# A change to a kernel

A Trainium2 kernel in raw Bass. Each change is traced through the code before it is run; then its result is given, and at the end why.

## The inputs

From the reference program:

~~~python
kernel_name = 'mk_vit_tower_d1_tok_img256_r4_5ad12a'
~~~

The reference program's inputs, by name, type and shape:

~~~text
x: float32 [2, 64, 64, 64]
L0_tok_bases: float32 [64, 3]
L0_tok_W_spline: float32 [64, 192]
L0_tok_b_spline: float32 [64]
L0_tok_W_base: float32 [64, 64]
L0_tok_b_base: float32 [64]
L0_attn_g: float32 []
L0_attn_W_uv: float32 [64, 384]
L0_attn_b_uv: float32 [384]
L0_attn_gamma: float32 [2, 128]
L0_attn_beta: float32 [2, 128]
L0_attn_W_o: float32 [128, 64]
L0_attn_b_o: float32 [64]
L0_ffn_ln1_w: float32 [64]
L0_ffn_ln2_w: float32 [64]
L0_ffn_wq: float32 [64, 64]
L0_ffn_wk: float32 [32, 64]
L0_ffn_wv: float32 [32, 64]
L0_ffn_wo: float32 [64, 64]
L0_ffn_router_w: float32 [8, 64]
L0_ffn_w1: float32 [8, 170, 64]
L0_ffn_w2: float32 [8, 64, 170]
L0_ffn_w3: float32 [8, 170, 64]
~~~

## The kernel

This version passes the check below. Parts that the changes do not touch are left out, as marked.

~~~python
from contextlib import ExitStack
import numpy as np
import concourse.bass as bass
from concourse import mybir
F32 = mybir.dt.float32
F32R = mybir.dt.float32r
BF16 = mybir.dt.bfloat16
ALU = mybir.AluOpType
ACT = mybir.ActivationFunctionType
AX = mybir.AxisListType
P = 128
BATCH, SEQ, C = 2, 4096, 64
TILES = BATCH * SEQ // P
BT = SEQ // P
CH = 512
CT = CH // P
CHUNKS = SEQ // CH
GH = 128
NH, NKV, HD = 4, 2, 16
QKV = (NH + 2 * NKV) * HD
ROPED = (NH + NKV) * HD
Q_PARTS = (0, 0, 1, 0, 2, 1)
K_PARTS = (0, 1, 0, 2, 0, 1)
STACK = len(Q_PARTS) * HD
SHIFT = 3
VW = 32
NE, TOPK, EHID = 8, 2, 170
HIDDEN = NE * EHID
HM = -(-HIDDEN // P)
LN_EPS, RMS_EPS, NORM_EPS = 1e-5, 1e-6, 1e-5
def bcast(ap, axis, n):
    a = ap.unsqueeze(axis)
    shape = list(a.shape)
    shape[axis] = n
    return a.broadcast_to(shape)
class Chain:
    def __init__(self, eng, sem):
        self.eng, self.sem, self.n, self.base = eng, sem, 0, None
    def then(self, ins):
        ins.then_inc(self.sem, 1)
        self.n += 1
    def ready(self):
        self.eng.wait_ge(self.sem, self.n if self.base is None else self.base + self.n)
    def enter(self, base):
        self.outer, self.base, self.n = self.n, base, 0
    def leave(self, per, times):
        assert self.n == per, self.n
        self.base, self.n = None, self.outer + per * times
# ... lines 49 to 51 left out
    def sb(self, name, shape, dt=F32):
        return self.ctx.enter_context(self.nc.sbuf_tensor(f"{self.tag}.{name}", shape, dt))
# ... lines 54 to 57 left out
def token_embedding(nc, d, H, XC, scale):
# ... lines 59 to 61 left out
    with ExitStack() as ctx:
# ... lines 63 to 76 left out
        inv = m.sb("inv", [P, TILES])
# ... lines 78 to 88 left out
        dve_chain = m.sem("dve_chain")
# ... lines 90 to 188 left out
def gated_attention(nc, d, H, XC, scale, ident):
    PAIRS = BT // 2
    with ExitStack() as ctx:
# ... lines 192 to 216 left out
        pS = m.ps("pS", [P, 4, 512])
        pO = m.ps("pO", [P, 512])
# ... lines 219 to 222 left out
        pair_made = m.sem("pair_made")
        xT_ready = m.sem("xT_ready")
        xT_made = m.sem("xT_made")
# ... lines 226 to 239 left out
        dve_chain = m.sem("dve_chain")
# ... lines 241 to 334 left out
        def _(pool):
# ... lines 336 to 339 left out
            pool.tensor_tensor(H[:], H[:], bcast(bo[:], 1, TILES), ALU.add).then_inc(bo_added, 1)
            with pool.Fori(0, BATCH) as b:
                with pool.Fori(0, CHUNKS) as c:
# ... lines 343 to 350 left out
                    pool.tensor_tensor(klo[:, bass.ds(c * CH, CH)], k[:], hi.bitcast(F32),
                                       ALU.subtract).then_inc(k_made, 1)
                    chain.leave(2, 0)
        @block.vector
        def _(dve):
            chain = Chain(dve, dve_chain)
            for credit, many in ((vb_made, 1), (q_made, 1), (relu_made, 2), (gated_made, 1), (h_made, 1)):
                dve.sem_inc(credit, many)
# ... lines 359 to 363 left out
            with dve.Fori(0, BATCH) as b:
                with dve.Fori(0, CHUNKS) as c:
                    n = b * CHUNKS + c
                    chain.enter(n * 4 + 2)
                    tiles = bass.ds(b * BT + c * CT, CT)
# ... lines 369 to 372 left out
                    dve.tensor_tensor(pair[:, :, C:2 * C], xn[:], pair[:, :, 0:C],
                                      ALU.subtract).then_inc(pair_made, 1)
                    dve.wait_ge(xT_ready, n + 1)
                    dve.tensor_copy(xT[:], pT).then_inc(xT_made, 1)
                    dve.wait_ge(proj_ready, 3 * n + 3)
                    dve.wait_ge(uv_made, 2 * n + 1)
                    dve.tensor_tensor(vb[:], pV.rearrange("p (t c) -> p t c", c=GH), bcast(bv[:], 1, CT),
                                      ALU.add).then_inc(vb_made, 1)
# ... lines 381 to 386 left out
                    dve.tensor_tensor(qlo[:, bass.ds(c * CH, CH)], q[:], hi.bitcast(F32),
                                      ALU.subtract).then_inc(q_made, 1)
                    chain.leave(4, 0)
                with dve.Fori(0, CHUNKS) as qb:
# ... lines 391 to 399 left out
                    dve.scalar_tensor_tensor(out=gated[:], in0=pO[:], scalar=1.0 / GH,
                                             in1=uT[:, bass.ds(qb * CH, CH)], op0=ALU.mult,
                                             op1=ALU.mult).then_inc(gated_made, 1)
                    dve.wait_ge(y_ready, n + 1)
                    tiles = bass.ds(b * BT + qb * CT, CT)
                    dve.tensor_tensor(H[:, tiles, :], pY[:, 0:CT * C].rearrange("p (t c) -> p t c", c=C),
                                      H[:, tiles, :], ALU.add).then_inc(h_made, 1)
def normed_input(nc, H, XC, X2, inv_rms):
    with ExitStack() as ctx:
# ... lines 409 to 415 left out
        inv = m.sb("inv", [P, TILES])
# ... lines 417 to 419 left out
        dve_chain = m.sem("dve_chain")
# ... lines 421 to 427 left out
        def _(dve):
# ... lines 429 to 431 left out
            dve.tensor_scalar(shifted[:], var[:], LN_EPS, None, ALU.add).then_inc(shifted_made, 1)
            dve.wait_ge(root_made, 1)
            chain.then(dve.reciprocal(inv[:], root[:]))
            chain.ready()
            chain.then(dve.tensor_tensor(X2[:], XC[:], bcast(inv[:], 2, C), ALU.mult))
            chain.then(dve.tensor_tensor(ms[:], var[:], inv[:], ALU.mult))
            chain.ready()
            chain.then(dve.tensor_tensor(ms[:], ms[:], inv[:], ALU.mult))
            chain.ready()
            dve.tensor_scalar(shifted[:], ms[:], RMS_EPS, None, ALU.add).then_inc(shifted_made, 1)
            dve.wait_ge(root_made, 2)
# ... lines 443 to 448 stand in the diff
    with ExitStack() as ctx:
        m = Scope(nc, ctx, "ca")
        wraw = m.sb("wraw", [P, QKV])
        whi = m.sb("whi", [P, QKV], F32R)
        wlo = m.sb("wlo", [P, QKV], F32R)
        woraw = m.sb("woraw", [P, C])
# ... lines 455 to 457 left out
        cos = m.sb("cos", [P, BT, HD])
        sin = m.sb("sin", [P, BT, HD])
        hx = m.sb("hx", [P, CT, C])
        pair = m.sb("pair", [P, CT, 2 * C])
        xT = m.sb("xT", [P, CH], F32R)
        direct = m.sb("direct", [P, CT, NH + NKV, HD])
        turned = m.sb("turned", [P, CT, NH + NKV, HD])
        QK = m.sb("QK", [P, BT, ROPED])
        KS = m.sb("KS", [P, CT, NKV, STACK], BF16)
# ... lines 467 to 473 stand in the diff
        probs = m.sb("probs", [P, 2, NH, CH])
        peaks = m.sb("peaks", [P, CT, NH, CHUNKS])
        peak = m.sb("peak", [P, CT, NH])
        left = m.sb("left", [P, CT, NH])
        shift = m.sb("shift", [P, CT, NH, SHIFT + 1], BF16)
        oT = m.sb("oT", [P, CH])
        inv = m.sb("inv", [P, CT, NH])
        y = m.sb("y", [P, CT, C])
        ypair = m.sb("ypair", [P, CT, 2 * C])
        yT = m.sb("yT", [P, CH], F32R)
        pS = m.ps("pS", [P, 2, 512])
        pM = m.ps("pM", [P, 4, 512])
        pO = m.ps("pO", [P, 512])
        pX = m.ps("pX", [P, 512])
# ... lines 488 to 491 left out
        pair_made = m.sem("pair_made")
        xT_ready = m.sem("xT_ready")
        xT_made = m.sem("xT_made")
        qkv_ready = m.sem("qkv_ready")
        roped = m.sem("roped")
        v_made = m.sem("v_made")
        ks_made = m.sem("ks_made")
        kT_ready = m.sem("kT_ready")
        kT_made = m.sem("kT_made")
        qs_made = m.sem("qs_made")
        qT_ready = m.sem("qT_ready")
        qT_made = m.sem("qT_made")
        raw_ready = m.sem("raw_ready")
        raw_free = m.sem("raw_free")
        shift_made = m.sem("shift_made")
        shiftT_ready = m.sem("shiftT_ready")
        shiftT_made = m.sem("shiftT_made")
        vs_made = m.sem("vs_made")
        scores_ready = m.sem("scores_ready")
        probs_made = m.sem("probs_made")
        weighed = m.sem("weighed")
        o_copied = m.sem("o_copied")
        oT_ready = m.sem("oT_ready")
        y_made = m.sem("y_made")
        yT_ready = m.sem("yT_ready")
        yT_made = m.sem("yT_made")
        wo_ready = m.sem("wo_ready")
        x3_made = m.sem("x3_made")
        dve_chain = m.sem("dve_chain")
# ... lines 521 to 524 left out
        def _(sp):
            for half in (0, C):
                sp.dma_start(wraw[half:half + C, :], d["wqkv"]).then_inc(weights_in, 16)
                sp.dma_start(woraw[half:half + C, :], d["wo"]).then_inc(weights_in, 16)
                sp.dma_start(ln1[half:half + C, :], d["ln1_w"]).then_inc(weights_in, 16)
            sp.dma_start(cos[:], d["cos"]).then_inc(weights_in, 16)
            sp.dma_start(sin[:], d["sin"]).then_inc(weights_in, 16)
        @block.tensor
        def _(pe):
# ... lines 534 to 675 stand in the diff
                s0 = b * FULL
                with act.Fori(0, CHUNKS) as c:
                    n = b * CHUNKS + c
                    gated_wait(roped, n + 1)
# ... lines 680 to 724 stand in the diff
            def gated_wait(sem, value):
                pool.wait_ge(sem, value)
                pool.sem_inc(pool_gate, 1)
            def chained():
                chain.ready()
                if chain.base is not None:
                    pool.sem_inc(pool_gate, 1)
            def stack(src, out, res, parts, signal):
                def block_of(i):
                    return out[:, :, :, i * HD:(i + 1) * HD]
# ... lines 735 to 741 left out
                chain.then(pool.tensor_tensor(res, res, block_of(first[1]), ALU.subtract))
                chained()
# ... lines 744 to 746 left out
                        chain.then(pool.tensor_copy(block_of(i), block_of(first[k])))
                chained()
                pool.sem_inc(signal, 1)
            pool.memset(VA[:], 0.0).then_inc(fills_done, 1)
            pool.wait_ge(fills_done, 1)
            pool.memset(KT[STACK:STACK + SHIFT, :, :], 1.0).then_inc(fills_done, 1)
# ... lines 753 to 758 stand in the diff
                with pool.Fori(0, CHUNKS) as c:
# ... lines 760 to 795 stand in the diff
            chain.then(dve.tensor_scalar(wraw[:], wraw[:], ln1[:, 0:1], None, ALU.mult))
            chain.ready()
            split_weights(dve, chain, wraw[:], whi[:], wlo[:])
            split_weights(dve, chain, woraw[:], wohi[:], wolo[:])
            chain.ready()
            dve.sem_inc(split_done, 1)
            SPLITS = chain.n
            PREP = 6
            TAIL = 11
            def gated_wait(sem, value):
                dve.wait_ge(sem, value)
                dve.sem_inc(dve_gate, 1)
            def chained():
                chain.ready()
                dve.sem_inc(dve_gate, 1)
# ... lines 811 to 830 stand in the diff
                    half = HD // 2
                    for lo, hi in ((0, half), (half, 0)):
                        chain.then(dve.tensor_tensor(turned[:, :, :, lo:lo + half], qk[:, :, :, hi:hi + half],
                                                     bcast(sin[:, own, lo:lo + half], 2, NH + NKV), ALU.mult))
                    chained()
                    chain.then(dve.tensor_tensor(QK[:, own, :].rearrange("p t (h e) -> p t h e", e=HD),
# ... lines 837 to 845 stand in the diff
                        gated_wait(raw_ready, 2 * unit + (k + 1))
                        dve.tensor_reduce(peaks[:, t, 2 * k:2 * k + 2, at].rearrange("p h c -> p (h c)"),
                                          pM[:, 2 * k:2 * k + 2, 0:keys], AX.X, ALU.max).then_inc(raw_free, 1)
                def make_shift(qb):
                    gated_wait(raw_free, 2 * (s0 + before(qb + 1)) + 2)
                    chain.then(dve.tensor_reduce(peak[:], peaks[:, :, :, 0:qb + 1], AX.X, ALU.max, negate=True))
                    chained()
                    chain.then(dve.tensor_copy(shift[:, :, :, 0], peak[:]))
                    chained()
                    chain.then(dve.tensor_tensor(left[:], peak[:], shift[:, :, :, 0], ALU.subtract))
                    chained()
                    chain.then(dve.tensor_copy(shift[:, :, :, 1], left[:]))
                    chained()
                    chain.then(dve.tensor_tensor(left[:], left[:], shift[:, :, :, 1], ALU.subtract))
                    chained()
# ... lines 861 to 911 stand in the diff
        square = m.sb("square", [P, TILES, C])
        ms = m.sb("ms", [P, TILES])
        root = m.sb("root", [P, TILES])
        inv = m.sb("inv", [P, TILES])
        rraw = m.sb("rraw", [P, NE])
# ... lines 917 to 928 left out
        earlier = m.sb("earlier", [P, NE, NE])
# ... lines 930 to 936 left out
        pair_made = m.sem("pair_made")
        xT_ready = m.sem("xT_ready")
        xT_made = m.sem("xT_made")
# ... lines 940 to 944 left out
        dve_chain = m.sem("dve_chain")
# ... lines 946 to 949 left out
        def _(sp):
            for half in (0, C):
                sp.dma_start(rraw[half:half + C, :], d["router"]).then_inc(weights_in, 16)
                sp.dma_start(ln2[half:half + C, :], d["ln2_w"]).then_inc(weights_in, 16)
            sp.dma_start(earlier[:], d["earlier"]).then_inc(weights_in, 16)
        @block.scalar
        def _(act):
# ... lines 957 to 959 left out
            act.activation(prob[:], prob[:], ACT.Exp).then_inc(exp_made, 1)
        @block.tensor
        def _(pe):
            pe.wait_ge(split_done, 1)
            with pe.Fori(0, N) as n:
                pe.wait_ge(pair_made, n + 1)
                for t in range(CT):
                    last = pe.transpose(pT[:, t * P:(t + 1) * P], pair[:, t, :], ident[:])
                last.then_inc(xT_ready, 1)
                pe.wait_ge(xT_made, n + 1)
# ... lines 970 to 976 left out
        def _(pool):
            pool.sem_inc(fT_made, 1)
            with pool.Fori(0, N) as n:
                pool.wait_ge(xT_made, n + 1)
                pool.sem_inc(pool_gate, 1)
                pool.tensor_copy(fT[:, bass.ds(n * CH, CH)], xT[:].bitcast(F32)).then_inc(fT_made, 1)
        @block.vector
        def _(dve):
# ... lines 985 to 996 left out
            dve.tensor_scalar(ms[:], ms[:], 1.0 / C, RMS_EPS, ALU.mult, ALU.add).then_inc(ms_made, 1)
# ... lines 998 to 1000 left out
            before = chain.n
            with dve.Fori(0, N) as n:
                chain.enter(n * 2 + before)
                tiles = bass.ds(n * CT, CT)
# ... lines 1005 to 1008 left out
                dve.tensor_tensor(pair[:, :, C:2 * C], flat[:], pair[:, :, 0:C], ALU.subtract).then_inc(pair_made, 1)
                dve.wait_ge(xT_ready, n + 1)
                dve.wait_ge(fT_made, n + 1)
                dve.sem_inc(dve_gate, 1)
                dve.tensor_copy(xT[:], pT[:]).then_inc(xT_made, 1)
# ... lines 1014 to 1021 left out
            dve.tensor_tensor(prob[:], logits[:], bcast(top[:], 2, NE), ALU.subtract).then_inc(margin_made, 1)
# ... lines 1023 to 1052 left out
def hidden_blocks():
    out = []
    for m in range(HM):
        rows = min(P, HIDDEN - m * P)
        out.append((rows, m * P // EHID, (m * P + rows - 1) // EHID + 1))
    return out
def experts(nc, d, H, X3, fT, weight, out):
# ... lines 1060 to 1062 left out
    with ExitStack() as ctx:
# ... lines 1064 to 1092 left out
        dve_chain = m.sem("dve_chain")
# ... lines 1094 to 1097 left out
        def _(sp):
# ... lines 1099 to 1105 left out
            rows = out.rearrange("b (t p) c -> p (b t) c", p=P)
# ... lines 1107 to 1115 left out
        def _(pe):
            def gated_wait(sem, value):
                pe.wait_ge(sem, value)
                pe.sem_inc(pe_gate, 1)
# ... lines 1120 to 1122 left out
            with pe.Fori(0, N) as n:
                rhs = fT[:, bass.ds(n * CH, CH)]
                def project(k):
                    rows = blocks[k][0]
                    cols = slice(k * P, k * P + rows)
                    gated_wait(act1_made, n * HM + (k + 1))
                    for w in (w1hi, w1lo):
                        last = pe.matmul(pA[0:rows, k % 2, :], w[:, cols], rhs, start=w is w1hi, stop=w is w1lo)
                    last.then_inc(a_ready, 1)
                    gated_wait(hidden_made, n * HM + (k + 1))
                    for w in (w3hi, w3lo):
                        last = pe.matmul(pB[0:rows, k % 2, :], w[:, cols], rhs, start=w is w3hi, stop=w is w3lo)
                    last.then_inc(b_ready, 1)
                def reduce(k):
                    rows, e0, e1 = blocks[k]
# ... lines 1138 to 1154 left out
        def _(act):
            act.sem_inc(act1_made, 2)
            with act.Fori(0, N) as n:
                for k in range(HM):
                    rows = blocks[k][0]
# ... lines 1160 to 1163 left out
        def _(dve):
# ... lines 1165 to 1175 left out
            before = chain.n
            with dve.Fori(0, N) as n:
                chain.enter(n * CT + before)
                for k in range(HM):
                    rows = blocks[k][0]
# ... lines 1181 to 1198 left out
                tiles = bass.ds(n * CT, CT)
# ... lines 1200 to 1202 left out
def program(nc, d, out):
    with ExitStack() as ctx:
# ... lines 1205 to 1209 left out
        identb = m.sb("identb", [P, P], BF16)
        rawmasks = m.sb("rawmasks", [P, 2, P])
        masks = m.sb("masks", [P, 2, P], BF16)
# ... lines 1213 to 1233 left out
def down_blocks(w2):
    rows = np.ascontiguousarray(w2.transpose(0, 2, 1)).reshape(HIDDEN, C)
# ... lines 1236 to 1243 left out
def shape_constants():
# ... lines 1245 to 1249 left out
    row, col = np.arange(P)[:, None], np.arange(P)[None, :]
    masks = np.stack([np.where(row > col, np.float32(-1e30), np.float32(0)),
                      np.where(col > row, np.float32(-1e30), np.float32(0))], axis=1)
    tiled = [np.ascontiguousarray(t.reshape(BT, P, HD).transpose(1, 0, 2)) for t in (cos, sin)]
    earlier = np.tril(np.ones((NE, NE), np.float32), -1)
    return {"earlier": np.ascontiguousarray(np.broadcast_to(earlier, (P, NE, NE))), "cos": tiled[0], "sin": tiled[1], "masks": np.ascontiguousarray(masks.astype(np.float32))}
# ... lines 1256 to 1292 left out
~~~

## The check

Each version is built for the chip and then run in the instruction-level simulator with its race detector on. The run must end, and the outputs must be finite and agree with the reference within bounds. A version can fail by a data race, a semaphore race, a deadlock, NaN or inf, wrong values, a read of memory that it has not written, or a refusal by the build. The simulator fills memory that was never written with NaN and refuses most reads of bytes that still belong to an earlier tile.

## Change 1, to the kernel above

~~~diff
--- before.py
+++ after.py
@@ -443,6 +443,7 @@
             chain.then(dve.reciprocal(inv_rms[:], root[:]))
             chain.ready()
 def causal_attention(nc, d, X2, inv_rms, ident, identb, masks):
+    LASTQ = CHUNKS - 1
     FULL = CHUNKS * (CHUNKS + 1) // 2 * CT
     def before(qb):
         return 2 * qb * (qb + 1)
@@ -467,7 +468,7 @@
         QS = m.sb("QS", [P, 2, CT, NH, STACK], BF16)
         rest = m.sb("rest", [P, CT, NH, HD])
         KT = m.sb("KT", [STACK + SHIFT, NKV, SEQ], BF16)
-        QT = m.sb("QT", [STACK + SHIFT, 2, NH, CH], BF16)
+        QT = m.sb("QT", [STACK + SHIFT, 3, NH, CH], BF16)
         VA = m.sb("VA", [P, BT, NKV, VW])
         VS = m.sb("VS", [P, CT, NKV, VW])
         zeros = m.sb("zeros", [P, CH], BF16)
@@ -534,142 +535,187 @@
             def gated_wait(sem, value):
                 pe.wait_ge(sem, value)
                 pe.sem_inc(pe_gate, 1)
-            pe.sem_inc(qT_ready, 2)
+            pe.sem_inc(qT_ready, 4)
             pe.sem_inc(weighed, CT)
+            pe.sem_inc(xT_ready, 1)
+            pe.sem_inc(qkv_ready, 1)
             pe.wait_ge(weights_in, 128)
             pe.wait_ge(split_done, 1)
             pe.wait_ge(fills_done, 3)
             with pe.Fori(0, BATCH) as b:
                 s0 = b * FULL
-                with pe.Fori(0, CHUNKS) as c:
-                    n = b * CHUNKS + c
-                    pe.wait_ge(pair_made, n + 1)
+                def turn_rows(n):
+                    gated_wait(pair_made, n + 1)
+                    gated_wait(xT_made, n + 1)
                     for t in range(CT):
                         last = pe.transpose(pT[:, t * P:(t + 1) * P], pair[:, t, :], ident[:])
                     last.then_inc(xT_ready, 1)
-                    pe.wait_ge(xT_made, n + 1)
-                    pe.wait_ge(v_made, n + 1)
+                def project(n):
+                    gated_wait(xT_made, n + 2)
+                    gated_wait(v_made, n + 1)
                     for t in range(CT):
                         for w in (whi, wlo):
                             last = pe.matmul(pQ[:, t * QKV:(t + 1) * QKV], xT[:, t * P:(t + 1) * P], w[:],
                                              start=w is whi, stop=w is wlo)
                     last.then_inc(qkv_ready, 1)
-                    pe.wait_ge(ks_made, n + 1)
-                    pe.wait_ge(kT_made, n + 1)
+                def turn_keys(n):
+                    gated_wait(ks_made, n + 1)
+                    gated_wait(kT_made, n + 1)
                     for kv in range(NKV):
                         for t in range(CT):
                             col = (kv * CT + t) * P
                             last = pe.transpose(pK[0:STACK, col:col + P], KS[:, t, kv, :], identb[:])
                     last.then_inc(kT_ready, 1)
+                n0 = b * CHUNKS
+                turn_rows(n0)
+                project(n0)
+                with pe.Fori(1, CHUNKS) as c:
+                    turn_rows(n0 + c)
+                    project(n0 + c)
+                    turn_keys(n0 + c - 1)
+                turn_keys(n0 + LASTQ)
                 gated_wait(kT_made, (b + 1) * CHUNKS + 1)
                 gated_wait(v_made, (b + 1) * CHUNKS + 1)
-                def turn_queries(qb):
+                def turn_queries(qb, half):
                     n = b * CHUNKS + qb
                     gated_wait(qs_made, n + 1)
-                    gated_wait(raw_free, 2 * (s0 + before(qb)) + 2)
-                    bank = pM[:].bitcast(BF16)
-                    for h in range(NH):
+                    gated_wait(qT_made, 2 * n + half + 1)
+                    bank = pX[:].bitcast(BF16)
+                    for h in range(2):
                         for t in range(CT):
-                            col = ((h % 2) * CT + t) * P
-                            last = pe.transpose(bank[0:STACK, h // 2, col:col + P], QS[:, qb % 2, t, h, :], identb[:])
+                            col = (h * CT + t) * P
+                            last = pe.transpose(bank[0:STACK, col:col + P], QS[:, qb % 2, t, 2 * half + h, :],
+                                                identb[:])
                     last.then_inc(qT_ready, 1)
-                    gated_wait(qT_made, n + 1)
-                def raw_scores(qb, c, t, diag=False):
-                    unit = s0 + before(qb) + 4 * c + t
+                def turn_shift(qb, half):
+                    n = b * CHUNKS + qb
+                    gated_wait(shift_made, n + 1)
+                    gated_wait(shiftT_made, 2 * n + half + 1)
+                    bank = pX[:].bitcast(BF16)
+                    for h in range(2):
+                        for t in range(CT):
+                            col = (h * CT + t) * P
+                            last = pe.transpose(bank[STACK:STACK + SHIFT, col:col + P],
+                                                shift[:, t, 2 * half + h, 0:SHIFT], identb[:])
+                    last.then_inc(shiftT_ready, 1)
+                def raw_scores(qb, order, c, t, diag=False):
+                    unit = s0 + before(qb) + order
                     keys = (t + 1) * P if diag else CH
-                    at = c * CH if diag or isinstance(c, int) else None
                     for k in range(2):
                         gated_wait(raw_free, 2 * unit + (k + 1))
                         for h in (2 * k, 2 * k + 1):
-                            rhs = KT[0:STACK, h // 2, at:at + keys] if at is not None else \
+                            rhs = KT[0:STACK, h // 2, c * CH:c * CH + keys] if isinstance(c, int) else \
                                 KT[0:STACK, h // 2, bass.ds(c * CH, CH)]
-                            last = pe.matmul(pM[:, h, 0:keys], QT[0:STACK, qb % 2, h, t * P:(t + 1) * P], rhs,
+                            last = pe.matmul(pM[:, h, 0:keys], QT[0:STACK, qb % 3, h, t * P:(t + 1) * P], rhs,
                                              start=True, stop=not diag)
                             if diag:
                                 last = pe.matmul(pM[:, h, t * P:keys], identb[:], masks[:, 1, :],
                                                  start=False, stop=True)
                         last.then_inc(raw_ready, 1)
-                def scores(qb, c, t, heads, diag=False):
-                    step = s0 + before(qb) + 4 * c + t
+                def scores(qb, order, c, t, heads, diag=False):
+                    step = s0 + before(qb) + order
                     q0 = t * P if diag else 0
-                    static = diag or isinstance(c, int)
                     for h in heads:
-                        gated_wait(probs_made, 4 * step + (h + 1))
-                        lhsT = KT[:, h // 2, (4 * c + t) * P:(4 * c + t + 1) * P] if static else \
+                        gated_wait(probs_made, 4 * step + (h - 1 if qb == LASTQ else h + 1))
+                        out = pM[:, h, :] if qb == LASTQ else pS[:, h % 2, :]
+                        lhsT = KT[:, h // 2, (4 * c + t) * P:(4 * c + t + 1) * P] if isinstance(c, int) else \
                             KT[:, h // 2, bass.ds(c * CH + t * P, P)]
-                        last = pe.matmul(pS[:, h % 2, q0:CH], lhsT, QT[:, qb % 2, h, q0:CH],
-                                         start=True, stop=not diag)
+                        last = pe.matmul(out[:, q0:CH], lhsT, QT[:, qb % 3, h, q0:CH], start=True, stop=not diag)
                         if diag:
-                            last = pe.matmul(pS[:, h % 2, q0:q0 + P], identb[:], masks[:, 0, :],
-                                             start=False, stop=True)
+                            last = pe.matmul(out[:, q0:q0 + P], identb[:], masks[:, 0, :], start=False, stop=True)
                         last.then_inc(scores_ready, 1)
-                def weigh(qb, c, t, diag=False):
-                    step = s0 + before(qb) + 4 * c + t
-                    q0 = t * P if diag else 0
+                def weigh(qb, order, slot, q0=0):
+                    step = s0 + before(qb) + order
                     gated_wait(vs_made, step + 1)
                     gated_wait(probs_made, 4 * step + 6)
                     for h in range(NH):
-                        last = pe.matmul(pO[VW * h:VW * h + VW, q0:CH], VS[:, t, h // 2, :],
-                                         probs[:, t % 2, h, q0:CH], start=False, stop=False,
+                        last = pe.matmul(pO[VW * h:VW * h + VW, q0:CH], VS[:, slot, h // 2, :],
+                                         probs[:, slot % 2, h, q0:CH], start=False, stop=False,
                                          skip_group_check=True)
                     last.then_inc(weighed, 1)
-                turn_queries(0)
-                for t in range(CT):
-                    raw_scores(0, 0, t, diag=True)
-                for qb in range(CHUNKS):
-                    n = b * CHUNKS + qb
-                    ahead = qb + 1 < CHUNKS
-                    if qb == 0:
-                        turn_shift(pe, gated_wait, pM, shift, identb, shift_made, shiftT_ready, n)
-                    gated_wait(shiftT_made, n + 1)
-                    if ahead:
-                        turn_queries(qb + 1)
-                    gated_wait(o_copied, n + 1)
-                    pe.matmul(pO[:], zeros[:, 0:P], zeros[:], start=True, stop=False, skip_group_check=True)
-                    if qb:
-                        with pe.Fori(0, qb) as c:
-                            for t in range(CT):
-                                scores(qb, c, t, (0, 1))
-                                if t:
-                                    weigh(qb, c, t - 1)
-                                scores(qb, c, t, (2, 3))
-                                if ahead:
-                                    raw_scores(qb + 1, c, t)
-                            weigh(qb, c, CT - 1)
-                    for t in range(CT):
-                        scores(qb, qb, t, (0, 1), diag=True)
-                        if t:
-                            weigh(qb, qb, t - 1, diag=True)
-                        scores(qb, qb, t, (2, 3), diag=True)
-                        if ahead:
-                            raw_scores(qb + 1, qb, t)
-                    weigh(qb, qb, CT - 1, diag=True)
-                    if ahead:
-                        for t in range(CT):
-                            raw_scores(qb + 1, qb + 1, t, diag=True)
-                    gated_wait(o_copied, n + 2)
-                    gated_wait(x3_made, n + 1)
+                def turn_output(qb):
+                    gated_wait(o_copied, b * CHUNKS + qb + 2)
                     for t in range(CT):
                         last = pe.transpose(pX[:, t * P:(t + 1) * P], oT[:, t * P:(t + 1) * P], ident[:])
                     last.then_inc(oT_ready, 1)
-                    if ahead:
-                        turn_shift(pe, gated_wait, pM, shift, identb, shift_made, shiftT_ready, n + 1)
-                    gated_wait(y_made, n + 1)
+                def turn_y(qb):
+                    gated_wait(y_made, b * CHUNKS + qb + 1)
                     for t in range(CT):
                         last = pe.transpose(pX[:, t * P:(t + 1) * P], ypair[:, t, :], ident[:])
                     last.then_inc(yT_ready, 1)
-                    gated_wait(yT_made, n + 1)
+                def project_y(qb):
+                    gated_wait(yT_made, b * CHUNKS + qb + 1)
                     for t in range(CT):
                         for w in (wohi, wolo):
                             last = pe.matmul(pX[:, t * C:(t + 1) * C], yT[:, t * P:(t + 1) * P], w[:],
                                              start=w is wohi, stop=w is wolo)
                     last.then_inc(wo_ready, 1)
+                for qb in (0, 1):
+                    for half in range(2):
+                        turn_queries(qb, half)
+                gated_wait(qT_made, 2 * (b * CHUNKS) + 5)
+                for t in range(CT):
+                    raw_scores(0, t, 0, t, diag=True)
+                for qb in range(CHUNKS):
+                    n = b * CHUNKS + qb
+                    ahead = qb + 1 < CHUNKS
+                    side = [(raw_scores, (qb + 1, t, qb + 1, t, True)) for t in range(CT)] + \
+                        [(raw_scores, (qb + 1, CT + t, qb, t)) for t in range(CT)] if ahead else []
+                    def maxima_work(units):
+                        for f, args in side[:units]:
+                            f(*args)
+                        del side[:units]
+                    if not ahead:
+                        gated_wait(raw_free, 2 * (s0 + FULL) + 2)
+                    else:
+                        gated_wait(qT_made, 2 * n + 5)
+                    maxima_work(1)
+                    gated_wait(x3_made, n + (qb == 0))
+                    turn_shift(qb, 0)
+                    maxima_work(1)
+                    turn_shift(qb, 1)
+                    maxima_work(1)
+                    gated_wait(shiftT_made, 2 * n + 3)
+                    gated_wait(o_copied, n + 1)
+                    pe.matmul(pO[:], zeros[:, 0:P], zeros[:], start=True, stop=False, skip_group_check=True)
+                    for o in range(CT):
+                        t = CT - 1 - o
+                        scores(qb, o, qb, t, (0, 1), diag=True)
+                        if o:
+                            weigh(qb, o - 1, o - 1, (t + 1) * P)
+                        scores(qb, o, qb, t, (2, 3), diag=True)
+                        maxima_work(2 if o else 1)
+                        if qb and o == 0:
+                            turn_output(qb - 1)
+                        if qb and o == 1:
+                            turn_y(qb - 1)
+                        if qb and o == 2:
+                            project_y(qb - 1)
+                        if qb + 2 < CHUNKS and o >= 2:
+                            if o == 2:
+                                gated_wait(x3_made, n + 1)
+                            turn_queries(qb + 2, o - 2)
+                    if qb:
+                        with pe.Fori(0, qb) as c:
+                            for t in range(CT):
+                                order = 4 * c + CT + t
+                                scores(qb, order, c, t, (0, 1))
+                                weigh(qb, order - 1, (t - 1) % CT)
+                                scores(qb, order, c, t, (2, 3))
+                                if ahead:
+                                    raw_scores(qb + 1, order + CT, c, t)
+                    weigh(qb, CT * (qb + 1) - 1, CT - 1)
+                turn_output(LASTQ)
+                turn_y(LASTQ)
+                project_y(LASTQ)
+                gated_wait(x3_made, (b + 1) * CHUNKS + 1)
         @block.scalar
         def _(act):
             def gated_wait(sem, value):
                 act.wait_ge(sem, value)
                 act.sem_inc(act_gate, 1)
-            for credit, many in ((v_made, 1), (kT_made, 1), (probs_made, 2), (o_copied, 1)):
+            for credit, many in ((v_made, 1), (kT_made, 1), (qT_made, 1), (shiftT_made, 1), (probs_made, 2),
+                                 (o_copied, 1)):
                 act.sem_inc(credit, many)
             act.wait_ge(fills_done, 3)
             with act.Fori(0, BATCH) as b:
@@ -680,45 +726,44 @@
                     act.activation(VA[:, bass.ds(c * CT, CT), :, 0:HD],
                                    pQ.rearrange("p (t n) -> p t n", n=QKV)[:, :, ROPED:QKV]
                                    .rearrange("p t (k e) -> p t k e", e=HD), ACT.Copy).then_inc(v_made, 1)
-                    gated_wait(kT_ready, n + 1)
+                    gated_wait(kT_ready, n + 2)
                     act.activation(KT[0:STACK, :, bass.ds(c * CH, CH)],
                                    pK[0:STACK, :].rearrange("p (k n) -> p k n", n=CH),
                                    ACT.Copy).then_inc(kT_made, 1)
-                def take_queries(qb):
-                    gated_wait(qT_ready, b * CHUNKS + qb + 3)
-                    act.activation(QT[0:STACK, qb % 2, :, :].rearrange("p h n -> p (h n)"),
-                                   pM[0:STACK, 0:2, :].bitcast(BF16).rearrange("p a n -> p (a n)"),
-                                   ACT.Copy).then_inc(qT_made, 1)
-                def take_shift(qb):
-                    gated_wait(shiftT_ready, b * CHUNKS + qb + 1)
-                    act.activation(QT[STACK:STACK + SHIFT, qb % 2, :, :].rearrange("p h n -> p (h n)"),
-                                   pM[STACK:STACK + SHIFT, 0:2, :].bitcast(BF16).rearrange("p a n -> p (a n)"),
-                                   ACT.Copy).then_inc(shiftT_made, 1)
-                def exps(qb, c, t, diag=False):
-                    step = s0 + before(qb) + 4 * c + t
-                    q0 = t * P if diag else 0
+                def take(ready, value, made, rows, qb, half):
+                    gated_wait(ready, value)
+                    act.activation(QT[rows, qb % 3, 2 * half:2 * half + 2, :].rearrange("p h n -> p (h n)"),
+                                   pX[rows, :].bitcast(BF16), ACT.Copy).then_inc(made, 1)
+                def take_queries(qb, half):
+                    take(qT_ready, 2 * (b * CHUNKS + qb) + half + 5, qT_made, slice(0, STACK), qb, half)
+                def take_shift(qb, half):
+                    take(shiftT_ready, 2 * (b * CHUNKS + qb) + half + 1, shiftT_made,
+                         slice(STACK, STACK + SHIFT), qb, half)
+                def exps(qb, order, slot, q0=0):
+                    step = s0 + before(qb) + order
                     gated_wait(weighed, step + (CT - 1))
                     for h in range(NH):
                         act.wait_ge(scores_ready, 4 * step + (h + 1))
-                        act.activation(probs[:, t % 2, h, q0:CH], pS[:, h % 2, q0:CH], ACT.Exp,
+                        src = pM[:, h, :] if qb == LASTQ else pS[:, h % 2, :]
+                        act.activation(probs[:, slot % 2, h, q0:CH], src[:, q0:CH], ACT.Exp,
                                        scale=float(HD) ** -0.5).then_inc(probs_made, 1)
-                take_queries(0)
+                for qb in (0, 1):
+                    for half in range(2):
+                        take_queries(qb, half)
                 for qb in range(CHUNKS):
-                    if qb == 0:
-                        take_shift(0)
-                    if qb + 1 < CHUNKS:
-                        take_queries(qb + 1)
+                    for half in range(2):
+                        take_shift(qb, half)
+                    for o in range(CT):
+                        exps(qb, o, o, (CT - 1 - o) * P)
+                        if qb + 2 < CHUNKS and o >= 2:
+                            take_queries(qb + 2, o - 2)
                     if qb:
                         with act.Fori(0, qb) as c:
                             for t in range(CT):
-                                exps(qb, c, t)
-                    for t in range(CT):
-                        exps(qb, qb, t, diag=True)
+                                exps(qb, 4 * c + CT + t, t)
                     gated_wait(weighed, s0 + before(qb + 1) + CT)
                     gated_wait(oT_ready, b * CHUNKS + qb + 1)
                     act.activation(oT[:], pO[:], ACT.Copy).then_inc(o_copied, 1)
-                    if qb + 1 < CHUNKS:
-                        take_shift(qb + 1)
         @block.gpsimd
         def _(pool):
             chain = Chain(pool, pool_chain)
@@ -753,6 +798,7 @@
             pool.wait_ge(fills_done, 2)
             pool.memset(VA[:, :, :, HD:HD + 1], 1.0).then_inc(fills_done, 1)
             pool.sem_inc(oT_ready, 1)
+            pool.sem_inc(kT_ready, 1)
             PER = 8
             with pool.Fori(0, BATCH) as b:
                 s0 = b * FULL
@@ -760,36 +806,38 @@
                     chain.enter(b * (2 * CHUNKS * PER) + c * PER)
                     n = b * CHUNKS + c
                     gated_wait(roped, n + 1)
+                    gated_wait(kT_ready, n + 1)
                     stack(QK[:, bass.ds(c * CT, CT), NH * HD:ROPED].rearrange("p t (h e) -> p t h e", e=HD),
                           KS[:], rest[:, :, 0:NKV, :], K_PARTS, ks_made)
                     chain.leave(PER, 0)
                 def stack_queries(qb):
                     chain.enter(b * (2 * CHUNKS * PER) + (CHUNKS + qb) * PER)
-                    gated_wait(qT_ready, b * CHUNKS + qb + 1)
+                    gated_wait(qT_ready, 2 * (b * CHUNKS + qb) + 2)
                     stack(QK[:, qb * CT:(qb + 1) * CT, 0:NH * HD].rearrange("p t (h e) -> p t h e", e=HD),
                           QS[:, qb % 2, :, :, :], rest[:], Q_PARTS, qs_made)
                     chain.leave(PER, 0)
-                def stage_values(qb, c, t):
-                    gated_wait(weighed, s0 + before(qb) + 4 * c + t + 1)
-                    tile = 4 * c + t if isinstance(c, int) else None
-                    src = VA[:, tile, :, :] if tile is not None else VA[:, bass.ds(c * CT + t, 1), :, :]
-                    dst = VS[:, t, :, :] if tile is not None else VS[:, t:t + 1, :, :]
-                    pool.tensor_copy(dst, src).then_inc(vs_made, 1)
-                stack_queries(0)
-                stack_queries(1)
+                def stage_values(qb, order, c, t, slot):
+                    gated_wait(weighed, s0 + before(qb) + order + 1)
+                    if isinstance(c, int):
+                        pool.tensor_copy(VS[:, slot, :, :], VA[:, 4 * c + t, :, :]).then_inc(vs_made, 1)
+                    else:
+                        pool.tensor_copy(VS[:, slot:slot + 1, :, :],
+                                         VA[:, bass.ds(c * CT + t, 1), :, :]).then_inc(vs_made, 1)
+                for qb in range(3):
+                    stack_queries(qb)
                 for qb in range(CHUNKS):
+                    for o in range(CT):
+                        stage_values(qb, o, qb, CT - 1 - o, o)
                     if qb:
                         with pool.Fori(0, qb) as c:
                             for t in range(CT):
-                                stage_values(qb, c, t)
-                    if qb + 2 < CHUNKS:
-                        stack_queries(qb + 2)
-                    for t in range(CT):
-                        stage_values(qb, qb, t)
+                                stage_values(qb, 4 * c + CT + t, c, t, t)
+                    if qb + 3 < CHUNKS:
+                        stack_queries(qb + 3)
         @block.vector
         def _(dve):
             chain = Chain(dve, dve_chain)
-            for credit, many in ((raw_free, 2), (x3_made, 1)):
+            for credit, many in ((raw_free, 2), (x3_made, 1), (xT_made, 1)):
                 dve.sem_inc(credit, many)
             dve.memset(zeros[:], 0.0)
             dve.wait_ge(weights_in, 128)
@@ -811,20 +859,22 @@
             with dve.Fori(0, BATCH) as b:
                 s0 = b * FULL
                 c0 = b * (CHUNKS * (PREP + TAIL)) + SPLITS
-                with dve.Fori(0, CHUNKS) as c:
-                    n = b * CHUNKS + c
-                    chain.enter(c0 + c * PREP)
+                def split(c):
                     tiles = bass.ds(b * BT + c * CT, CT)
-                    own = bass.ds(c * CT, CT)
                     chain.then(dve.tensor_tensor(hx[:], X2[:, tiles, :], bcast(inv_rms[:, tiles], 2, C), ALU.mult))
                     chained()
+                    gated_wait(xT_ready, b * CHUNKS + c + 1)
                     chain.then(dve.tensor_copy(pair[:, :, 0:C].bitcast(F32R), hx[:]))
                     chained()
                     dve.tensor_tensor(pair[:, :, C:2 * C], hx[:], pair[:, :, 0:C],
                                       ALU.subtract).then_inc(pair_made, 1)
-                    gated_wait(xT_ready, n + 1)
+                def take_rows(c):
+                    gated_wait(xT_ready, b * CHUNKS + c + 2)
+                    gated_wait(qkv_ready, b * CHUNKS + c + 1)
                     dve.tensor_copy(xT[:], pT).then_inc(xT_made, 1)
-                    gated_wait(qkv_ready, n + 1)
+                def rope(c):
+                    own = bass.ds(c * CT, CT) if not isinstance(c, int) else slice(c * CT, (c + 1) * CT)
+                    gated_wait(qkv_ready, b * CHUNKS + c + 2)
                     qk = pQ.rearrange("p (t n) -> p t n", n=QKV)[:, :, 0:ROPED].rearrange(
                         "p t (h e) -> p t h e", e=HD)
                     chain.then(dve.tensor_tensor(direct[:], qk, bcast(cos[:, own, :], 2, NH + NKV), ALU.mult))
@@ -837,9 +887,21 @@
                                                  direct[:], turned[:], ALU.add))
                     chained()
                     dve.sem_inc(roped, 1)
+                chain.enter(c0)
+                split(0)
+                chain.leave(2, 0)
+                with dve.Fori(0, LASTQ) as c:
+                    chain.enter(c0 + 2 + c * PREP)
+                    take_rows(c)
+                    split(c + 1)
+                    rope(c)
                     chain.leave(PREP, 0)
-                def maxima(qb, c, t, diag=False):
-                    unit = s0 + before(qb) + 4 * c + t
+                chain.enter(c0 + 2 + LASTQ * PREP)
+                take_rows(LASTQ)
+                rope(LASTQ)
+                chain.leave(4, 0)
+                def maxima(qb, order, c, t, diag=False):
+                    unit = s0 + before(qb) + order
                     keys = (t + 1) * P if diag else CH
                     at = slice(c, c + 1) if isinstance(c, int) else bass.ds(c, 1)
                     for k in range(2):
@@ -861,51 +923,60 @@
                     chain.then(dve.tensor_copy(shift[:, :, :, 2], left[:]))
                     chained()
                     dve.sem_inc(shift_made, 1)
+                def normalise(qb):
+                    gated_wait(oT_ready, b * CHUNKS + qb + 2)
+                    o = pX[:].rearrange("p (t h e) -> p t h e", h=NH, e=VW)
+                    chain.then(dve.reciprocal(inv[:], o[:, :, :, HD]))
+                    chained()
+                    chain.then(dve.tensor_tensor(y[:].rearrange("p t (h e) -> p t h e", e=HD), o[:, :, :, 0:HD],
+                                                 bcast(inv[:], 3, HD), ALU.mult))
+                    chained()
+                    chain.then(dve.tensor_copy(ypair[:, :, 0:C].bitcast(F32R), y[:]))
+                    chained()
+                    chain.then(dve.tensor_tensor(ypair[:, :, C:2 * C], y[:], ypair[:, :, 0:C], ALU.subtract))
+                    chained()
+                    dve.sem_inc(y_made, 1)
+                def take_y(qb):
+                    gated_wait(yT_ready, b * CHUNKS + qb + 1)
+                    dve.tensor_copy(yT[:], pX[:]).then_inc(yT_made, 1)
+                def add_y(qb):
+                    gated_wait(wo_ready, b * CHUNKS + qb + 1)
+                    tiles = bass.ds(b * BT + qb * CT, CT)
+                    chain.then(dve.tensor_tensor(X2[:, tiles, :], pX[:, 0:CT * C].rearrange("p (t c) -> p t c", c=C),
+                                                 X2[:, tiles, :], ALU.add))
+                    chained()
+                    dve.sem_inc(x3_made, 1)
                 chain.enter(c0 + CHUNKS * PREP)
                 for t in range(CT):
-                    maxima(0, 0, t, diag=True)
+                    maxima(0, t, 0, t, diag=True)
                 make_shift(0)
                 for qb in range(CHUNKS):
-                    n = b * CHUNKS + qb
-                    if qb + 1 < CHUNKS:
+                    ahead = qb + 1 < CHUNKS
+                    if ahead:
+                        for t in range(CT):
+                            maxima(qb + 1, t, qb + 1, t, diag=True)
+                    if qb:
+                        normalise(qb - 1)
+                    if ahead:
+                        for t in range(2):
+                            maxima(qb + 1, CT + t, qb, t)
+                    if qb:
+                        take_y(qb - 1)
+                    if ahead:
+                        for t in range(2, CT):
+                            maxima(qb + 1, CT + t, qb, t)
+                    if qb:
+                        add_y(qb - 1)
+                    if ahead:
                         if qb:
                             with dve.Fori(0, qb) as c:
                                 for t in range(CT):
-                                    maxima(qb + 1, c, t)
-                        for t in range(CT):
-                            maxima(qb + 1, qb, t)
-                        for t in range(CT):
-                            maxima(qb + 1, qb + 1, t, diag=True)
+                                    maxima(qb + 1, 4 * c + (2 * CT + t), c, t)
                         make_shift(qb + 1)
-                    gated_wait(oT_ready, n + 2)
-                    o = pX[:].rearrange("p (t h e) -> p t h e", h=NH, e=VW)
-                    chain.then(dve.reciprocal(inv[:], o[:, :, :, HD]))
-                    chained()
-                    chain.then(dve.tensor_tensor(y[:].rearrange("p t (h e) -> p t h e", e=HD), o[:, :, :, 0:HD],
-                                                 bcast(inv[:], 3, HD), ALU.mult))
-                    chained()
-                    chain.then(dve.tensor_copy(ypair[:, :, 0:C].bitcast(F32R), y[:]))
-                    chained()
-                    chain.then(dve.tensor_tensor(ypair[:, :, C:2 * C], y[:], ypair[:, :, 0:C], ALU.subtract))
-                    chained()
-                    dve.sem_inc(y_made, 1)
-                    gated_wait(yT_ready, n + 1)
-                    dve.tensor_copy(yT[:], pX[:]).then_inc(yT_made, 1)
-                    gated_wait(wo_ready, n + 1)
-                    tiles = bass.ds(b * BT + qb * CT, CT)
-                    chain.then(dve.tensor_tensor(X2[:, tiles, :], pX[:, 0:CT * C].rearrange("p (t c) -> p t c", c=C),
-                                                 X2[:, tiles, :], ALU.add))
-                    chained()
-                    dve.sem_inc(x3_made, 1)
+                normalise(LASTQ)
+                take_y(LASTQ)
+                add_y(LASTQ)
                 chain.leave(CHUNKS * TAIL, 0)
-def turn_shift(pe, gated_wait, pM, shift, identb, shift_made, shiftT_ready, n):
-    gated_wait(shift_made, n + 1)
-    bank = pM[:].bitcast(BF16)
-    for h in range(NH):
-        for t in range(CT):
-            col = ((h % 2) * CT + t) * P
-            last = pe.transpose(bank[STACK:STACK + SHIFT, h // 2, col:col + P], shift[:, t, h, 0:SHIFT], identb[:])
-    last.then_inc(shiftT_ready, 1)
 def routing(nc, d, X3, ident, fT, weight):
     with ExitStack() as ctx:
         m = Scope(nc, ctx, "ro")
~~~

### Trace

1. Hunks in diff order.
 - `LASTQ = 7` is added.
 - QT grows from 2 to 3 slots (+4096 B per partition).
 - PE: new credits are `qT_ready` 4, `xT_ready` 1 and `qkv_ready` 1. Preparation is pipelined. Query and shift transposes move from pM to pX in halves. The diagonal goes first. The last query block scores into pM. Output work for qb-1 moves inside iteration qb.
 - ACT: credits `qT_made` and `shiftT_made`; `take` reads pX; `exps` reads pM for LASTQ.
 - Pool: credits `kT_ready`, and the stacking and staging order changes.
 - DVE: credits `xT_made`; preparation is split; `normalise`, `take_y` and `add_y` are delayed by one block. The old `turn_shift` is removed.

2. Preparation counts, n = 0. DVE `split(0)` waits xT_ready 1 (the credit). PE `turn_rows(0)` waits pair_made 1 and xT_made 1, then raises xT_ready to 2. `take_rows(0)` waits 2 and raises xT_made to 2. `project(0)` waits xT_made 2 and v_made 1, then raises qkv_ready to 2. `rope(0)` waits 2. For n = 1, `project` waits xT_made 3, and `take_rows(1)` stands after `rope(0)` in DVE order with `chained()` between, so pQ has been read; v_made 2 covers ACT's read. xT is protected by `gated_wait(qkv_ready, ...+1)`, and pair by xT_ready n+1. hx is rewritten only after xT_ready was seen in `take_rows`. These close.

3. Keys: does the shift of `turn_keys` by one block cycle? PE runs project(1), then turn_keys(0). project(1) needs V(0), which ACT issues before its KT(0) wait on kT_ready 2. turn_keys(0) gives that 2. No cycle. Pool's credit to kT_ready precedes ks_made, and so every PE increment; KS reuse waits kT_ready n+1. For n = 8 that is 9, one credit plus eight.

4. The lines that define pT, pQ and pK are left out. The passing code ordered turn_rows(n) against neither V(n-1) nor KT(n-1) on ACT, nor project(n) against KT(n-1). Sharing one bank would already have raced there, so the pipelining meets separate banks.

5. DVE chain: 2 for split(0), seven times 6, then 4, is 48 = 8*6. TAIL is make_shift 6, normalise 4 and add_y 1, each eight times: 88. The assertions hold.

6. Queries: turn_queries(qb, half) brings qT_ready to 2n+half+5, which is what `take_queries` waits for. Its pX guard, qT_made 2n+half+1, is the count after the previous take. stack_queries waits 2n+2; for qb = 2 that is 6, reached after turn_queries(0,1), so QS slot 0 is free. QT slots in iteration qb are qb, qb+1 and qb+2 mod 3, all distinct; slot (qb+2)%3 was last read by scores(qb-1), earlier on PE. The Trainium skill's TensorE page says matmuls start and complete in program order.

7. Units: before(qb) = 2qb(qb+1). Block qb+1 has 4 diagonal, 4 with c = qb, and 4qb looped at order 4c+8+t. PE uses `order + CT` with order = 4c+4+t, equal to DVE's. For qb = 0 that gives 8 = before(2)-before(1). `side` is drained 1+1+1+1+2+2 = 8. DVE interleaves normalise after 4, take_y after 6 and add_y after 8, and PE issues turn_output, turn_y and project_y before anything that needs them. No cycle.

8. Slots: order mod 4 equals slot. The weigh of order-1 uses q0 = (t+1)*P, the q0 of the previous diagonal tile; order 3 has q0 = 0. exps waits weighed step+3, so weigh(step-2) is done, which suits two probs slots. VS waits step+1, so weigh(step-4) is done. LASTQ waits probs_made 4*step+h-1, the previous step's read of the same pM bank. Its first step is covered by raw_free 2*(s0+FULL)+2, with FULL = 144 = before(8).

9. pX hand-overs for a middle trip, b = 0, qb = 3. `gated_wait(qT_made, 2 * n + 5)` covers queries of block 4. `gated_wait(x3_made, n + (qb == 0))` waits 3: the credit plus add_y(0) and add_y(1), so project_y(1)'s result has been read. shiftT_made 2n+3 covers both shift halves before turn_output(2). turn_y waits y_made, project_y waits yT_made. Then `gated_wait(x3_made, n + 1)` at o == 2 waits 4, add_y(2) done, before turn_queries(5,0). All closed.

10. pX in the last trip, qb = 7, b = 0. At the start x3_made 7 means add_y(0..5) done. o = 0 does turn_output(6), o = 1 turn_y(6), o = 2 project_y(6), which writes pX[:, 0:256] and raises wo_ready to 7. The x3_made wait lies inside `if qb + 2 < CHUNKS and o >= 2`; 9 < 8 is false, so it is skipped. What else holds `turn_output(LASTQ)` until add_y(6) has read pX?
 - After project_y(6) PE waits on probs_made (ACT), vs_made (Pool) and, in turn_output(7), `gated_wait(o_copied, b * CHUNKS + qb + 2)`, value 9 (ACT).
 - ACT in that stretch waits weighed, scores_ready and `oT_ready` 8. oT_ready 8 comes from PE's turn_output(6) plus Pool's credit, before project_y(6).
 - Pool waits weighed only.
 - raw_free was waited at the trip's start; DVE has no maxima left in qb = 7.
 None of these can carry a DVE completion of add_y(6).

11. The DVE side: `add_y(6)` waits wo_ready 7 and runs a tensor_tensor that reads `pX[:, 0:CT * C]`, raising x3_made to 8. PE's `pe.transpose(pX[:, t * P:(t + 1) * P], oT...)` of block 7 writes the same bytes and bank. The next wait that includes DVE progress is `gated_wait(y_made, ...)` in turn_y(7), behind those writes; the x3_made 9 wait follows project_y(7). Nothing orders the write after the read. In time, 28 looped steps usually separate them, so the values would likely be right, but the order is absent. The PSUM page of the Trainium skill also makes a PE write beside a Vector read in one bank and quadrant a collision.

12. Remaining places. The LASTQ tail otherwise alternates through y_made and yT_made, and the final x3_made 9 protects batch 1. shift is rewritten by make_shift(qb+1) only after maxima of the third diagonal unit, whose raw scores follow turn_shift(qb,1) on PE. oT is guarded by oT_ready n+1. `take` moves 1024 bf16 columns of one bank into 2*512 QT elements, at start partitions 0 and 96. No further fault.

13. Weighing: counts, slots and shapes agree, and no cycle or wrong value was found. One hand-over of pX is unordered on every schedule: DVE's read in add_y(6) against PE's turn_output(7), once per batch. The race detector is expected to report it; the doubt is only whether it needs the accesses to come close in time. Forecast: a data race on pX.

Verdict before the run: it fails with a data race (chance of passing: 13 in 100).

### Result

The version failed with a data race.

~~~text
PsumBankConflict: PSUM bank conflict (core 0): PE WRITE(ca.pX) and the earlier DVE READ(ca.pX) both use PSUM bank 7, partitions 0-31, and nothing orders them: the earlier instruction is DVE instruction #902 and engine PE is only synchronized with DVE instructions through #901.
Prior Instruction I-11181 : DVE TensorTensor out=[dt.float32@all.XC_set:R[DVE_tmp_11188][[4096, 128], [1, 256]]] in=[dt.float32@ca.pX_set:[[512, 128], [1, 256]], dt.float32@all.XC_set:R[DVE_tmp_11188][[4096, 128], [1, 256]]] op=AluOpType.add  update:S[ca.dve_chain]++1
Current Instruction I-6113 :  PE Matmult out=[dt.float32@ca.pX_set:[[512, 128], [1, 128]]] in=[dt.float32@all.ident_set:[[128, 128], [1, 128]], dt.float32@ca.oT_set:[[512, 128], [1, 128]]] start_tensor_calc=True stop_tensor_calc=True is_transpose=True tile_size=(128, 128) tile_position=(0, 0) 
~~~

## Trying a fix

Steps 10 and 11 found it: DVE #902, I-11181, is add_y(6) reading `ca.pX`; PE I-6113 is `turn_output(LASTQ)` writing bank 7 while synchronized only through #901. The repair needs x3_made to reach 1 + 8b + 7 = (b + 1) * CHUNKS directly before that write.

~~~diff
--- before.py
+++ after.py
@@ -706,4 +706,5 @@
                                     raw_scores(qb + 1, order + CT, c, t)
                     weigh(qb, CT * (qb + 1) - 1, CT - 1)
+                gated_wait(x3_made, (b + 1) * CHUNKS)
                 turn_output(LASTQ)
                 turn_y(LASTQ)
~~~

The new wait carries add_y(6)'s completion to PE in both batches: 8, then 16. It cannot cycle, since project_y(6) already stands earlier on PE and DVE reaches add_y(6) before normalise(7). The increment to one more comes only after project_y(7), so it is ordered after this wait. Batch 1 may not have been checked before the stop; its credits and slot reuse recount cleanly, and left-out bank aliases are the remaining doubt. Chance of passing: 90 in 100.

The patched version passed the check.

The pass confirms the cause and clears the doubt about batch 1 in the simulator; the patched version was not run on a chip. The patch cures the fault: `turn_output(LASTQ)` now follows the read by add_y(6). It adds one wait per batch, on work the pX write has to follow anyway, and keeps the rest of the change. The left-out bank aliases named in the forecast raised no report.

## Why change 1 failed

The deciding rule is in the message and in the Trainium skill's PSUM page: a PE write and a Vector read of one bank and quadrant must be kept apart. The page makes simultaneous accesses a collision, with wrong read data. Before the change, `gated_wait(x3_made, n + 1)` stood before every output transpose. On a chip 28 looped steps lie between `project_y(6)` and `turn_output(LASTQ)`, so an overlap of add_y(6)'s read with the write is possible but unlikely; not run.

The trace in hindsight. The forecast was right, and by the reported cause. Step 10 decided it: it evaluated the guard at qb = 7 and found no wait by which PE could learn of `add_y(6)`. Step 11 named the exact pair. Step 4 rested on left-out lines: it inferred separate banks for pT, pQ and pK from what the passing code leaves unordered.

The result settles step 13's doubt whether the detector needs the accesses close in time: it reported the pair for lack of order. The patched version's pass supports the counts and slots of steps 2, 3 and 5 to 9 in the simulator. Step 12's claim that the tail's later hand-overs are ordered stands too.

To carry over. When consumer work is delayed by one iteration and its PSUM buffer's release wait sits inside a condition for another user of that buffer, evaluate the condition in the last iterations and check that the buffer's next writer, in the loop or after it, is still ordered after the last reader.
